# A change to a kernel

A Trainium2 kernel in raw Bass. Each change is traced through the code before it is run; then its result is given, and at the end why.

## The inputs

From the reference program:

~~~python
kernel_name = 'mk_sandwich_d1_jaxref_r8_2d8a92'
~~~

The reference program's inputs, by name, type and shape:

~~~text
L0_attn_x: float32 [2, 1024, 128]
L0_attn_w_in: float32 [384, 128]
L0_attn_kernel_offsets: float32 [16, 16]
L0_attn_kernel_amplitudes: float32 [16, 16]
L0_attn_kernel_sharpness: float32 [16, 16]
L0_ffn_ln1_w: float32 [128]
L0_ffn_ln1_b: float32 [128]
L0_ffn_w_qkv: float32 [128, 384]
L0_ffn_w_proj: float32 [128, 128]
L0_ffn_ln2_w: float32 [128]
L0_ffn_ln2_b: float32 [128]
L0_ffn_gate_w: float32 [128, 8]
L0_ffn_gate_b: float32 [8]
L0_ffn_w1: float32 [8, 128, 512]
L0_ffn_w2: float32 [8, 512, 128]
~~~

## The kernel

This version passes the check below. Parts that the changes do not touch are left out, as marked.

~~~python
import concourse.bass as bass
from concourse import mybir
from contextlib import ExitStack
import numpy as np
def sandwich_kernel(nc, x, w_in, offsets, amplitudes, sharpness, ln1_w, ln1_b, w_qkv, w_proj,
                    ln2_w, ln2_b, gate_w, gate_b, w1, w2, out):
    fp32, bf16 = mybir.dt.float32, mybir.dt.bfloat16
    ALU, ACT, AX = mybir.AluOpType, mybir.ActivationFunctionType, mybir.AxisListType
    B, L, D = x.shape
    P = 128
    T = B * L
    TT = T // P
    H = offsets.shape[0]
    NK = offsets.shape[1]
    DH = D // H
    SCALE = float(np.float32(1.0) / np.sqrt(np.float32(DH)))
    EPS = 1e-5
    E, _, HID = w1.shape
    HC = HID // P
    U = B * H
    QB = L // P
    N = 512
    G = T // N
    TG = N // P
    LEAST = -3.0e38
    PAIRS = H // 2
    KR = 7 * DH
    QK_DMAS = 8
    HP = P // 2
    UB = 8
    TAW = 2 * L - P
    SKW = 2 * L - 32
    VM = 32
    NS = (T - E) // P + E
# ... lines 35 to 38 left out
    qp_dram = [nc.dram_tensor(f"q_parts{a}", (H, DH, 3, T), bf16, kind="Internal").ap() for a in range(2)]
    kp_dram = [nc.dram_tensor(f"k_parts{a}", (H, 3, DH, T), bf16, kind="Internal").ap() for a in range(2)]
    maxima_dram = nc.dram_tensor("maxima_rows", (2, 3 * QB, P), bf16, kind="Internal").ap()
    bias_dram = nc.dram_tensor("bias_rows", (H, 2 * L), fp32, kind="Internal").ap()
    bp_dram = nc.dram_tensor("bias_parts", (H, 3, 2 * L), bf16, kind="Internal").ap()
    with ExitStack() as ctx:
# ... lines 45 to 56 left out
        bias_tab = tables[:, 0:2 * TAW].rearrange("p (s c) -> p s c", s=2)
        more_rows = sb("more_rows", [P, 2, 2, T], bf16)
        skew = feat[:, :].bitcast(bf16).rearrange("p (s c) -> p s c", s=2)
        no_use = [y_res[:, n * TG:(n + 1) * TG, :].rearrange("p t d -> p (t d)").bitcast(bf16) for n in range(2)]
        q_ring = [q_rows[:, 0], q_rows[:, 1], more_rows[:, 0, 0], more_rows[:, 0, 1]]
        k_ring = [k_rows[:, 0], k_rows[:, 1], more_rows[:, 1, 0], more_rows[:, 1, 1]]
        prob_mem = sb("prob_mem", [P, 2 * QB * L])
# ... lines 64 to 66 left out
        bias_row = prob_mem[:, 6144:6144 + N]
        bias_rest = prob_mem[:, 6144 + N:6144 + 2 * N]
        bias_parts = prob_mem[:, 7168:7168 + 3 * N // 2].bitcast(bf16).rearrange("p (t n) -> p t n", t=3)
# ... lines 70 to 72 left out
        at = [0]
        def inside(n):
            at[0] += n
            return prob_mem[:, at[0] - n:at[0]]
# ... lines 77 to 82 left out
        assert at[0] <= 2 * QB * L
        v_ring = sb("v_ring", [P, 2, TT, VM])
        o_ring = sb("o_ring", [P, 2, L // 4])
# ... lines 86 to 95 left out
        amp_sel = sb("amp_sel", [P, 2, VM])
        ident = sb("ident", [P, P])
        ident_b = sb("ident_b", [P, P], bf16)
# ... lines 99 to 106 left out
        flip = sb("flip", [96, 32], bf16)
        unit_max = sb("unit_max", [P, 2, QB])
        max_rest = sb("max_rest", [P, 2, QB])
        max_parts = sb("max_parts", [P, 2, 3 * QB], bf16)
        max_rows = sb("max_rows", [3 * QB, 2, P], bf16)
# ... lines 112 to 114 left out
        before = sb("before", [P, P], bf16)
# ... lines 116 to 142 left out
        bank = ctx.enter_context(nc.psum_tensor("bank", [P, 8, N], fp32))
        SA = [bank[:, 0:2, :], bank[:, 2:4, :]]
        SB = [bank[:, 4 + n, :] for n in range(3)]
        AV = bank[:, 7, 0:L // 4]
        LAST_OUT = bank[:, 4, 0:2 * P]
        def spread_ap(ap, *dims):
            return bass.AP(ap.tensor, ap.offset, [list(ap.ap[0])] + [list(d) for d in dims])
# ... lines 150 to 166 left out
        bias_stored = sem("bias_stored")
# ... lines 168 to 186 left out
        v_evac = [sem(f"v{a}_evac") for a in range(2)]
        parts_stored = [sem(f"parts{a}_stored") for a in range(2)]
        first_loaded = [sem(f"first{a}_loaded") for a in range(2)]
        qk_loaded = [[sem(f"qk{a}_loaded{s}") for s in range(4)] for a in range(2)]
        bias_split = sem("bias_split")
        bias_parts_stored = sem("bias_parts_stored")
        skew_loaded = [sem(f"skew_loaded{s}") for s in range(2)]
        tab_loaded = [sem(f"tab_loaded{s}") for s in range(2)]
        sa_done = [sem(f"sa{a}_done") for a in range(2)]
        max_done = [sem(f"max{a}_done") for a in range(2)]
        sb_done = [sem(f"sb{a}_done") for a in range(2)]
        exp_done = [sem(f"exp{a}_done") for a in range(2)]
# ... lines 199 to 203 left out
        unit_scaled = [sem(f"unit{a}_scaled") for a in range(2)]
        split_step = [sem(f"split{a}_step") for a in range(2)]
        max_t_mm = [sem(f"max{a}_t_mm") for a in range(2)]
        max_copied = [sem(f"max{a}_copied") for a in range(2)]
# ... lines 208 to 233 left out
        out_ready = sem("out_ready")
        out_stored = sem("out_stored")
        past_wait_dve = sem("past_wait_dve")
        past_wait_pool = sem("past_wait_pool")
        ACT_TILES = (1, 2, 2, 1, 1, 2)
        def act_tiles_before(n):
            return G * sum(ACT_TILES[:n])
        def dve_tiles_before(n):
            return n * TT - act_tiles_before(n)
        def norm_group_out(eng, n, g):
            eng.wait_ge(ln_out_dve, dve_tiles_before(n) + (g + 1) * (TG - ACT_TILES[n]))
# ... lines 245 to 261 stand in the diff
        def _(sp):
            x_tiles = x.rearrange("b (t p) d -> p (b t) d", p=P)
            for g in range(G):
                sp.dma_start(x_res[:, g * TG:(g + 1) * TG, :], x_tiles[:, g * TG:(g + 1) * TG, :]).then_inc(x_loaded[g], 16)
                if g == 0:
                    for n, v in enumerate((offsets, amplitudes, sharpness)):
                        sp.dma_start(bias_par[:, n, :], v.rearrange("(t h) k -> (h k) t", t=2)).then_inc(bias_loaded, 16)
            sp.dma_start(w_in_nat[:], w_in.rearrange("(c p) d -> p c d", p=P)).then_inc(w_in_loaded, 16)
            sp.dma_start(w_qkv_sb[:], w_qkv.rearrange("d (c n) -> d c n", c=3)).then_inc(weights_loaded, 16)
            sp.dma_start(w_proj_sb[:], w_proj).then_inc(weights_loaded, 16)
            sp.dma_start(gate_w_sb[:], gate_w).then_inc(weights_loaded, 16)
            sp.dma_start(gate_b_sb[:], bass.AP(gate_b.tensor, gate_b.offset, [[0, P], [1, E]])).then_inc(weights_loaded, 16)
            for n, v in enumerate((ln1_w, ln1_b, ln2_w, ln2_b)):
                sp.dma_start(ln_par[:, n:n + 1], v.rearrange("(d o) -> d o", o=1)).then_inc(weights_loaded, 16)
            def store_bias():
                sp.wait_ge(bias_out, 1)
                for c in range(4):
                    sp.dma_start(bias_dram[:, c * N:(c + 1) * N], bias_row[VM * c:VM * c + H, :]).then_inc(bias_stored, 16)
            def store_parts(a, groups):
                for g in groups:
                    cols = slice(g * N, (g + 1) * N)
                    sp.wait_ge(part_lo[a], 2 * g + 1)
                    sp.dma_start(qp_dram[a][:, :, :, cols].rearrange("h d t n -> (h d) t n"),
                                 parts[:, 0, :, cols]).then_inc(parts_stored[a], 16)
                    sp.wait_ge(part_lo[a], 2 * g + 2)
                    for t in range(3):
                        sp.dma_start(kp_dram[a][:, t, :, cols], parts[:, 1, t, cols]).then_inc(parts_stored[a], 16)
                    if a == 0 and g == 0:
                        store_bias()
# ... lines 291 to 297 stand in the diff
                    ring = (q_ring, k_ring)[s][slot]
                    one = (qp_dram, kp_dram)[s][a][bass.ds(h, 1), 0, 0, lo:hi]
                    pairs = ([[0, 2], [T, 3 * DH]], [[T, 2 * DH], [0, 3]])[s]
                    last = (qp_dram[a][bass.ds(h, 1), :, 0, lo:hi], kp_dram[a][bass.ds(h, 1), 2, :, lo:hi])[s]
                    for f in range(2):
                        sp.dma_start(ring[f * HP:f * HP + 6 * DH, lo:hi],
                                     bass.AP(one.tensor, one.offset, pairs + [[1, hi - lo]])).then_inc(loaded, 16)
                        sp.dma_start(ring[f * HP + 6 * DH:f * HP + KR, lo:hi],
                                     last.rearrange("o d n -> (o d) n")).then_inc(loaded, 16)
            def first_rows(a):
                store_parts(a, range(G // 2))
# ... lines 309 to 322 stand in the diff
                             w2[e].rearrange("(c p) d -> p c d", p=P)).then_inc(moe_loaded, 16)
# ... lines 324 to 338 stand in the diff
                sp.dma_start(maxima_dram[ul % 2], max_rows[:, ul % 2, :]).then_inc(mrow_stored[a], 16)
                sp.wait_ge(mrow_stored[a], 16 * (u + 1))
                maxima = maxima_dram[ul % 2].rearrange("(p q) c -> p (q c)", p=3)
                for f in range(2):
# ... lines 343 to 369 stand in the diff
                    body(i)
                body(U // UB - 1, last=True)
            stage(0)
            first_rows(1)
            rows_of(1, 1, 1, qk_loaded[1][1])
            stage(1)
            token_tiles = tokens_dram.rearrange("(t p) d -> p t d", p=P)
            for g in range(G):
                norm_group_out(sp, 4, g)
                sp.dma_start(token_tiles[:, g * TG:(g + 1) * TG, :], norm[:, g * TG:(g + 1) * TG, :]).then_inc(tokens_stored, 16)
            sp.wait_ge(y_scattered, 16 * NS)
# ... lines 381 to 389 left out
        def _(pool):
            steps = [0]
            def chain(ins):
                steps[0] += 1
                ins.then_inc(pool_step, 1)
                pool.wait_ge(pool_step, steps[0])
            nc.gpsimd.iota(rel_pos, [[-1, 2 * L]], base=L - 1, channel_multiplier=0,
# ... lines 397 to 400 left out
            nc.gpsimd.tensor_copy(ident_b[:], ident[:]).then_inc(ident_ready, 1)
            nc.gpsimd.memset(eps_col[:], EPS).then_inc(ident_ready, 1)
            chain(nc.gpsimd.memset(amp_sel[:], 1.0))
            chain(nc.gpsimd.affine_select(out=amp_sel[:], in_=amp_sel[:], compare_op=ALU.is_ge, fill=0.0, base=0,
                                          pattern=[[P, 2], [-NK, VM]], channel_multiplier=1))
            nc.gpsimd.affine_select(out=amp_sel[:], in_=amp_sel[:], compare_op=ALU.is_ge, fill=0.0,
                                    base=NK - 1, pattern=[[-P, 2], [NK, VM]], channel_multiplier=-1).then_inc(mask_ready, 1)
            pool.wait_ge(ident_ready, 2)
            pool.wait_ge(mask_ready, 1)
            for rows in (32, 96):
                chain(nc.gpsimd.memset(k_rows[rows:rows + 32], -1.0))
                chain(nc.gpsimd.memset(more_rows[rows:rows + 32, 1], -1.0))
# ... lines 413 to 415 left out
            chain(nc.gpsimd.memset(flip[:], 0.0))
            for n in range(3):
                chain(nc.gpsimd.affine_select(out=flip[:], in_=flip[:], compare_op=ALU.not_equal, fill=1.0,
# ... lines 419 to 430 left out
            for dst, pattern, base, per_row in ((tile_start, [[P, NS + 1]], 0, 0), (tile_no, [[1, NS]], 0, 0),
                                                (next_tile_no, [[1, TT]], 1, 0), (row_no, [[0, 1]], 0, 1),
                                                (col_no, [[1, P]], 0, 0), (spare_no, [[P, NS]], P + T, 1)):
                chain(nc.gpsimd.iota(dst[:], pattern, base=base, channel_multiplier=per_row,
                                     allow_small_or_imprecise_dtypes=True))
            pool.sem_inc(moe_consts_ready, 1)
            def v_of(a, h, slot, wait):
                if wait:
                    pool.wait_ge(av_done[a], B * (h - 1))
                pool.sem_inc(past_wait_pool, 1)
                nc.gpsimd.tensor_copy(v_ring[:, slot, :, 0:DH],
                                      v_nat[:, :, bass.ds(h * DH, DH)]).then_inc(v_ready[a], 1)
            pool.wait_ge(bias_out, 1)
            nc.gpsimd.tensor_copy(bias_parts[:, 0, :], bias_row).then_inc(bias_split, 1)
            pool.wait_ge(bias_split, 1)
            nc.gpsimd.tensor_tensor(bias_rest, bias_row, bias_parts[:, 0, :], ALU.subtract).then_inc(bias_split, 1)
            pool.wait_ge(bias_split, 2)
            nc.gpsimd.tensor_copy(bias_parts[:, 1, :], bias_rest).then_inc(bias_split, 1)
            pool.wait_ge(bias_split, 3)
            nc.gpsimd.tensor_tensor(bias_parts[:, 2, :], bias_rest, bias_parts[:, 1, :], ALU.subtract).then_inc(bias_split, 1)
            def split_maxima(a, u, slot):
                pool.wait_ge(max_done[a], QB * (u + 1))
                m, r = unit_max[:, slot, :], max_rest[:, slot]
                hi, mid, lo = (max_parts[:, slot, n * QB:(n + 1) * QB] for n in range(3))
# ... lines 455 to 461 left out
            def stage(a):
                pool.wait_ge(v_evac[a], G)
                if a:
                    pool.wait_ge(av_done[0], U)
                split_maxima(a, 0, 0)
                split_maxima(a, 1, 1)
                def body(i, first=False, last=False):
                    for ul in range(UB):
                        if ul % 2 == 0:
                            v_of(a, 4 * i + ul // 2, (ul // 2) % 2, not (first and ul < 4))
                        if not (last and ul >= UB - AU):
                            split_maxima(a, UB * i + ul + AU, ul % 2)
                body(0, first=True)
                with pool.Fori(1, U // UB - 1) as i:
                    body(i)
                body(U // UB - 1, last=True)
            stage(0)
            def add_odd_groups(dst, wait, added):
                for g in range(1, G, 2):
                    ts = slice(g * TG, (g + 1) * TG)
                    wait(g)
                    nc.gpsimd.tensor_tensor(dst[:, ts, :], dst[:, ts, :], norm[:, ts, :], ALU.add).then_inc(added, 1)
# ... lines 484 to 486 left out
            def gather(j):
                if j >= 4:
                    pool.wait_ge(slot_t_mm, j - 3)
                nc.gpsimd.indirect_dma_start(out=slot_rows[:, j % 4, :], out_offset=None, in_=tokens_dram,
                                             in_offset=bass.IndirectOffsetOnAxis(ap=gather_u[:, j:j + 1], axis=0)
# ... lines 492 to 497 left out
            for j in range(NS):
                pool.wait_ge(y_ready, j + 1)
                nc.gpsimd.indirect_dma_start(out=moe_dram, out_offset=bass.IndirectOffsetOnAxis(ap=token_u[:, j:j + 1], axis=0),
# ... lines 501 to 505 left out
        def _(act):
            def norm_part(n, src, dst):
# ... lines 508 to 510 left out
                for g in range(G):
                    for t in range((g + 1) * TG - ACT_TILES[n], (g + 1) * TG):
                        nc.scalar.activation(dst[:, t, :], src[:, t, :], ACT.Identity, scale=rstd[:, t:t + 1],
                                             bias=shift_by[:, t:t + 1]).then_inc(ln_out_act, 1)
            def projections(a):
                for g in range(G):
                    cols = slice(g * N, (g + 1) * N)
# ... lines 518 to 523 left out
                    nc.scalar.copy(v_nat[:, g * TG:(g + 1) * TG, :],
                                   bank[:, g, :].rearrange("p (t d) -> p t d", t=TG)).then_inc(v_evac[a], 1)
# ... lines 526 to 532 left out
            act.wait_ge(ident_ready, 2)
            norm_part(0, x_res, norm)
            act.wait_ge(w_t_mm, 1)
            nc.scalar.copy(w_in_t[:].rearrange("p c d -> p (c d)"), bank[:, 4, 0:3 * D]).then_inc(w_t_ready, 1)
            act.wait_ge(sharp_ready, 2)
            for t in range(2):
                act.wait_ge(bias_sq, t + 1)
                nc.scalar.activation(bias_e[:, t, :], bias_e[:, t, :], ACT.Exp,
                                     scale=neg_sharp[:, t:t + 1]).then_inc(bias_exp, 1)
            def evacuate(a, u, slot, wait):
                act.wait_ge(av_done[a], u + 1)
                if wait:
# ... lines 545 to 552 stand in the diff
                            act.wait_ge(av_done[a], u - 1)
# ... lines 554 to 567 stand in the diff
            norm_part(2, x_res, y_res)
            norm_part(3, y_res, norm)
            projections(1)
            stage(1)
            norm_part(4, y_res, norm)
            for g in range(G // 2):
                act.wait_ge(tp_done, 3 * G + g + 1)
                nc.scalar.activation(feat[:, g * N:(g + 1) * N], bank[:, g, :], ACT.Identity, scale=ln_par[:, 2:3],
                                     bias=ln_par[:, 3:4]).then_inc(feat_ready, 1)
            def four_tiles(i, first=False, tiles=4):
                for n in range(tiles):
# ... lines 579 to 585 left out
            with act.Fori(1, BODIES - 1) as i:
# ... lines 587 to 590 left out
        def _(dve):
# ... lines 592 to 595 left out
            def norm_stats(n, src, before=None):
                for t in range(TT):
                    if before and t % TG == 0:
                        before(t // TG)
                    nc.vector.bn_stats(stats[:, t, :], src[:, t, :]).then_inc(ln_stats, 1)
# ... lines 601 to 603 left out
            def norm_apply(n, src, dst, then=None, then_groups=range(G)):
# ... lines 605 to 609 left out
                for g in range(G):
                    for t in range(g * TG, (g + 1) * TG - ACT_TILES[n]):
                        nc.vector.tensor_scalar(dst[:, t, :], src[:, t, :], meanvar[:, t, 0:1], rstd[:, t:t + 1],
# ... lines 613 to 620 left out
            for t in range(2):
                ins = nc.vector.tensor_scalar(amp_sel[:, t, :], amp_sel[:, t, :], bias_par[:, 1, t:t + 1], None, ALU.mult)
            ins.then_inc(amp_ready, 1)
            def feature_major(a, par=None, groups=range(G), banks=G, ready=feat_ready):
                for g in groups:
                    dve.wait_ge(tp_done, a * G + g + 1)
                    dst, src = feat[:, g * N:(g + 1) * N], bank[:, g % banks, :]
                    if par is None:
                        nc.vector.tensor_copy(dst, src).then_inc(ready, 1)
                    else:
                        nc.vector.tensor_scalar(dst, src, ln_par[:, par:par + 1], ln_par[:, par + 1:par + 2],
                                                ALU.mult, ALU.add).then_inc(ready, 1)
            def projections(a):
                for g in range(G):
                    cols = slice(g * N, (g + 1) * N)
# ... lines 636 to 646 left out
                        dve.wait_ge(bias_mm, 1)
                        nc.vector.tensor_copy(bias_row, bank[:, 3, :]).then_inc(bias_out, 1)
            feature_major(0)
            projections(0)
            def scale_unit(a, u, h, b, slot, out):
                out_t = out.rearrange("p (s c m) -> p c s m", s=2, c=4)
                dve.wait_ge(unit_t_mm[a], u + 1)
                dve.sem_inc(past_wait_dve, 1)
                nc.vector.reciprocal(recip[:, slot], out_t[:, :, :, DH]).then_inc(unit_recip[a], 1)
                dve.wait_ge(unit_recip[a], u + 1)
                dve.sem_inc(past_wait_dve, 1)
# ... lines 658 to 666 stand in the diff
                    bias = bass.AP(tab.tensor, tab.offset, [list(tab.ap[0]), [-1, L]])
                    nc.vector.tensor_tensor_reduce(out=no_use[qb % 2], in0=scores, in1=bias, scale=1.0, scalar=LEAST, op0=ALU.add,
# ... lines 669 to 688 stand in the diff
                        done = last and ul >= UB - AU
                        if a == 0 and ul % B == 0 and not done:
# ... lines 691 to 704 stand in the diff
                body(U // UB - 1, last=True)
            stage(0)
            def last_units(g):
                if g == G // 2:
                    scale_unit(0, U - 1, H - 1, 1, 1, LAST_OUT)
                dve.wait_ge(unit_scaled[0], U - 1 if g < G // 2 else U)
            norm_stats(1, norm, last_units)
            def add_x(g, ts):
                nc.vector.tensor_tensor(x_res[:, ts, :], x_res[:, ts, :], norm[:, ts, :], ALU.add).then_inc(x_added[0], 1)
            norm_apply(1, norm, norm, add_x, range(0, G, 2))
            norm_stats(2, x_res, lambda g: dve.wait_ge(x_added[g % 2], g // 2 + 1))
# ... lines 716 to 723 left out
            def add_projection(g):
                if g == G // 2:
                    scale_unit(1, U - 1, H - 1, 1, 1, LAST_OUT)
# ... lines 727 to 736 left out
            def chain(ins):
                n[0] += 1
                ins.then_inc(gate_step, 1)
# ... lines 740 to 788 left out
            def weights(i, n, first):
                j = 4 * i + n
                e = dve.value_load(expert_u[0:1, bass.ds(j, 1)], min_val=0, max_val=E - 1)
# ... lines 792 to 794 left out
                nc.vector.tensor_copy(w_ring[:, n, :], w_moe[:, bass.ds(e, 1), :].rearrange("p o w -> p (o w)")).then_inc(w_ready, 1)
            def result(i, n):
# ... lines 797 to 799 left out
                nc.vector.tensor_copy(slot_y[:, bass.ds(j, 1), :].rearrange("p o d -> p (o d)"),
# ... lines 801 to 809 left out
            def four_tiles(i, first=False, last=False):
                for n in range(LAST if last else 4):
                    if not (last and n + 1 >= LAST):
                        features(i + (n + 1) // 4, (n + 1) % 4)
                    if not (last and n + 2 >= LAST):
# ... lines 815 to 817 left out
                    elif not first:
# ... lines 819 to 823 left out
            with dve.Fori(1, BODIES - 1) as i:
                four_tiles(i)
            four_tiles(BODIES - 1, last=True)
# ... lines 827 to 838 left out
        def _(pe):
            pe.wait_ge(ident_ready, 1)
            pe.wait_ge(w_in_loaded, 16)
            for c in range(3):
                ins = nc.tensor.transpose(bank[:, 4, c * D:(c + 1) * D], w_in_nat[:, c, :], ident[:])
            ins.then_inc(w_t_mm, 1)
            def keep_warm(n):
                for _ in range(n):
                    nc.tensor.matmul(bank[:, 6, :], ident_b[:], spread_ap(ident_b[:, :], [0, N // P], [1, P]), start=True, stop=True)
            def transposes(a, src, wait):
                for g in range(G):
                    wait(g)
                    for tt in range(TG):
                        ins = nc.tensor.transpose(bank[:, g, tt * P:(tt + 1) * P], src[:, g * TG + tt, :], ident[:])
                    ins.then_inc(tp_done, 1)
            def bias_rows():
# ... lines 855 to 857 left out
                for t in range(2):
                    for c in range(4):
                        ins = nc.tensor.matmul(bank[VM * c:VM * (c + 1), 3, :], amp_sel[:, t, :],
                                               bias_e[:, t, c * N:(c + 1) * N],
                                               start=(t == 0), stop=(t == 1), tile_position=(0, VM * c))
                ins.then_inc(bias_mm, 1)
            def projections(a, wq, wk, wv):
                for g in range(G):
                    cols = slice(g * N, (g + 1) * N)
# ... lines 867 to 875 left out
                    for tt in range(TG):
                        t = g * TG + tt
                        ins = nc.tensor.matmul(bank[:, g, tt * P:(tt + 1) * P], feat[:, t * P:(t + 1) * P], wv,
                                               start=True, stop=True)
                    ins.then_inc(v_mm[a], 1)
# ... lines 881 to 885 left out
            def to_natural(a, u, slot, out):
                pe.wait_ge(o_ready[a], u + 1)
                for half in range(2):
                    ins = nc.tensor.transpose(out[:, half * P:(half + 1) * P], o_ring[:, slot, half * P:(half + 1) * P], ident[:])
                ins.then_inc(unit_t_mm[a], 1)
            def scores_a(slot, head_slot, b, qb, f):
                rows = slice(f * HP, f * HP + KR)
                return nc.tensor.matmul(SA[slot][:, f, :], q_ring[head_slot][rows, b * L + qb * P:b * L + (qb + 1) * P],
                                        k_ring[head_slot][rows, b * L + f * N:b * L + (f + 1) * N], start=True, stop=True)
            def weigh_v(a, ul, kb, last_inc):
                head_slot, b = (ul // B) % 2, ul % B
                W = L // 4
                for c in range(4):
                    ins = nc.tensor.matmul(AV[VM * c:VM * (c + 1), :], v_ring[:, head_slot, b * QB + kb, :],
                                           prob[:, ul % 2, kb, c * W:(c + 1) * W], start=(kb == 0), stop=(kb == QB - 1),
                                           tile_position=(0, VM * c))
                if last_inc:
                    ins.then_inc(av_done[a], 1)
            def before_av(a, i, ul, guard_bank):
                u = 4 * i + ul
                if ul % 2 == 0:
                    pe.wait_ge(v_ready[a], 2 * i + ul // 2 + 1)
                if guard_bank:
# ... lines 909 to 950 stand in the diff
                    for ul in range(UB):
                        u, lu = UB * i + ul, ul + AU
                        done = last and lu >= UB
                        no_max, no_out = last and ul == UB - 1, first and ul < 2
                        pe.wait_ge(mrow_loaded[a][ul % 2], 32 * (4 * i + ul // 2 + 1))
                        if a == 0 and ul % B == 0:
                            pe.wait_ge(skew_loaded[(ul // B) % 2], 16 * (2 * i + ul // (2 * B) + 1))
                        for kb in range(QB):
# ... lines 959 to 986 stand in the diff
                            if kb < 2:
                                if not (first and ul == 0):
                                    pe.wait_ge(exp_done[a], 2 * (QB * (u - 1) + kb + 6) + 2)
                                    weigh_v(a, (ul - 1) % UB, kb + 6, kb == 1)
                            elif kb > 2:
                                if kb == 3:
                                    before_av(a, UB // 4 * i, ul, not (first and ul == 0))
                                pe.wait_ge(exp_done[a], 2 * (QB * u + kb - 2) + 2)
                                for late in range(0 if kb == 3 else kb - 2, kb - 1):
                                    weigh_v(a, ul, late, False)
                body(0, first=True)
                with pe.Fori(1, U // UB - 1) as i:
                    body(i)
                body(U // UB - 1, last=True)
            stage(0)
            pe.wait_ge(exp_done[0], 2 * QB * U)
            for kb in (6, 7):
                weigh_v(0, 3, kb, kb == 7)
            to_natural(0, U - 1, 1, LAST_OUT)
            pe.wait_ge(unit_scaled[0], U)
# ... lines 1007 to 1012 left out
            pe.wait_ge(v_evac[1], G)
            stage(1)
            def output_transposes(groups):
                for g in groups:
                    for tt in range(TG):
                        ins = nc.tensor.transpose(bank[:, g % 2, tt * P:(tt + 1) * P], norm[:, g * TG + tt, :], ident[:])
                    ins.then_inc(tp_done, 1)
            def output_projection(groups):
                for g in groups:
                    pe.wait_ge(feat_ready, 2 * G + g + 1)
                    for tt in range(TG):
                        t = g * TG + tt
                        ins = nc.tensor.matmul(bank[:, 2 + g, tt * P:(tt + 1) * P], feat[:, t * P:(t + 1) * P], w_proj_sb[:],
                                               start=True, stop=True)
                    ins.then_inc(proj_mm, 1)
            pe.wait_ge(unit_scaled[1], U - 1)
            output_transposes(range(G // 2))
            pe.wait_ge(exp_done[1], 2 * QB * U)
            for kb in (6, 7):
                weigh_v(1, 3, kb, kb == 7)
            output_projection(range(G // 2))
            to_natural(1, U - 1, 1, LAST_OUT)
            pe.wait_ge(unit_scaled[1], U)
# ... lines 1036 to 1041 left out
            for t in range(TT):
# ... lines 1043 to 1047 left out
                ins = nc.tensor.matmul(bank[:, 7, t * E:(t + 1) * E], feat[:, t * P:(t + 1) * P], gate_w_sb[:], start=True, stop=True)
            ins.then_inc(gate_mm, 1)
# ... lines 1050 to 1052 left out
            for t in range(TT):
                ins = nc.tensor.matmul(out_tiles_e[:, (t + 1) * E:], ones_b[:], spread_ap(onehot[:, t, :], [0, TT - t], [1, E]),
                                       start=False, stop=(t == TT - 1))
            ins.then_inc(rank_mm, 1)
            pe.wait_ge(numbers_ready, 3)
            for t in range(TT):
                ins = nc.tensor.matmul(bank[:, 7, 0:2 * NS], has_place[:, t, :], numbers[:, t].rearrange("p a j -> p (a j)"),
                                       start=(t == 0), stop=(t == TT - 1))
            ins.then_inc(numbers_mm, 1)
# ... lines 1062 to 1067 left out
            def up(i, n, first):
# ... lines 1069 to 1073 left out
                for c in range(HC):
                    ins = nc.tensor.matmul(bank[:, 2 + n % 2, c * P:(c + 1) * P], w_ring[:, n, c * P:(c + 1) * P],
                                           slot_feat[:, n, :], start=True, stop=True)
                ins.then_inc(up_mm, 1)
            def down(i, n, first):
# ... lines 1079 to 1082 left out
                for c in range(HC):
                    ins = nc.tensor.matmul(bank[:, 4 + n % 2, 0:D], hidden[:, n % 2, c, :],
                                           w_ring[:, n, HID + c * D:HID + (c + 1) * D], start=(c == 0), stop=(c == HC - 1))
                ins.then_inc(down_mm, 1)
            def four_tiles(i, first=False, last=False):
                for n in range(LAST if last else 4):
                    if not (last and n + 1 >= LAST):
# ... lines 1090 to 1093 left out
                    elif not first:
# ... lines 1095 to 1097 left out
            with pe.Fori(1, BODIES - 1) as i:
                four_tiles(i)
            four_tiles(BODIES - 1, last=True)
# ... lines 1101 to 1120 left out
~~~

## The check

Each version is built for the chip and then run in the instruction-level simulator with its race detector on. The run must end, and the outputs must be finite and agree with the reference within bounds. A version can fail by a data race, a semaphore race, a deadlock, NaN or inf, wrong values, a read of memory that it has not written, or a refusal by the build. The simulator fills memory that was never written with NaN and refuses most reads of bytes that still belong to an earlier tile.

## Change 1, to the kernel above

~~~diff
--- before.py
+++ after.py
@@ -245,17 +245,34 @@
             eng.wait_ge(ln_out_act, act_tiles_before(n) + (g + 1) * ACT_TILES[n])
         WARM = 12
         MAX_AT = 2
-        max_t = [SA[n][0:3 * QB, 1, 0:P // 2].bitcast(bf16) for n in range(2)]
         AU = 2
-        def sa_slot(ul, kb):
-            return (ul * (QB + 1) + kb + (kb > MAX_AT)) % 2
-        def out_slot(ul):
-            return (ul * (QB + 1) + MAX_AT + 1) % 2
-        HALVES = 2 * QB * UB
-        def sb_before(n):
-            if n >= 3:
-                return 3
-            return next(d for d in range(1, HALVES) if (HALVES + n - d) % HALVES % 3 == n and n - d < 0)
+        EU = 2 * QB + 1
+        OUT = 2 * MAX_AT + 2
+        def entry(ul, kb, f):
+            return ul * EU + 2 * kb + f + (kb > MAX_AT)
+        def out_entry(ul):
+            return ul * EU + OUT
+        def b_bank(n):
+            n %= EU * UB
+            return SB[n % 3 if n < EU * UB - 1 else 1]
+        def bank_user(n):
+            m = n - 1
+            while b_bank(m) is not b_bank(n):
+                m -= 1
+            ul, r = m // EU, m % EU
+            return ul, (None if r == OUT else r - (r > OUT))
+        def out_of(n):
+            return b_bank(n)[:, 0:2 * P]
+        def max_t(n):
+            return b_bank(n)[0:3 * QB, 2 * P:2 * P + P // 2].bitcast(bf16)
+        def table_of(queue, h, slot, half):
+            row = bias_dram[bass.ds(h, 1), half * HP:half * HP + TAW]
+            src = bass.AP(row.tensor, row.offset, [[1, HP], [1, TAW]])
+            queue.dma_start(bias_tab[half * HP:(half + 1) * HP, slot, :], src).then_inc(tab_loaded[slot], 16)
+        def skew_of(queue, h, slot):
+            row = bp_dram[bass.ds(h, 1), 0, 0:SKW]
+            src = bass.AP(row.tensor, row.offset, [[2 * L, 3], [1, 32], [1, SKW]])
+            queue.dma_start(skew[0:96, slot, 0:SKW], src).then_inc(skew_loaded[slot], 16)
         ctx.enter_context(nc.allow_non_contiguous_dma(reason="head rows and skewed tables"))
         block = ctx.enter_context(nc.Block())
         @block.sync
@@ -291,7 +308,10 @@
                     if a == 0 and g == 1:
                         sp.wait_ge(bias_stored, 16 * 4)
                         for half in range(2):
-                            table_of(0, 0, half)
+                            table_of(sp, 0, 0, half)
+                        sp.wait_ge(bias_split, 4)
+                        for c in range(4):
+                            sp.dma_start(bp_dram[:, :, c * N:(c + 1) * N], bias_parts[VM * c:VM * c + H]).then_inc(bias_parts_stored, 16)
                 sp.wait_ge(parts_stored[a], 16 * 4 * (groups[-1] + 1))
             def rows_of(a, h, slot, loaded, which=(0, 1), lo=0, hi=T):
                 for s in which:
@@ -309,14 +329,6 @@
                 rows_of(a, 0, 0, first_loaded[a], lo=0, hi=L)
                 store_parts(a, range(G // 2, G))
                 rows_of(a, 0, 0, qk_loaded[a][0], lo=L, hi=T)
-            def table_of(h, slot, half):
-                row = bias_dram[bass.ds(h, 1), half * HP:half * HP + TAW]
-                src = bass.AP(row.tensor, row.offset, [[1, HP], [1, TAW]])
-                sp.dma_start(bias_tab[half * HP:(half + 1) * HP, slot, :], src).then_inc(tab_loaded[slot], 16)
-            def skew_of(h, slot):
-                row = bp_dram[bass.ds(h, 1), 0, 0:SKW]
-                src = bass.AP(row.tensor, row.offset, [[2 * L, 3], [1, 32], [1, SKW]])
-                sp.dma_start(skew[0:96, slot, 0:SKW], src).then_inc(skew_loaded[slot], 16)
             def experts_of(e):
                 sp.dma_start(w_moe[:, e, 0:HID], w1[e]).then_inc(moe_loaded, 16)
                 sp.dma_start(w_moe[:, e, HID:2 * HID].rearrange("p (c d) -> p c d", c=HC),
@@ -324,15 +336,6 @@
             sp.wait_ge(ones_ready, 1)
             first_rows(0)
             rows_of(0, 1, 1, qk_loaded[0][1])
-            for half in range(2):
-                table_of(1, 1, half)
-            sp.wait_ge(bias_split, 4)
-            for c in range(4):
-                sp.dma_start(bp_dram[:, :, c * N:(c + 1) * N], bias_parts[VM * c:VM * c + H]).then_inc(bias_parts_stored, 16)
-            sp.wait_ge(bias_parts_stored, 16 * 4)
-            sp.wait_ge(v_evac[0], G)
-            for h in range(2):
-                skew_of(h, h)
             def maxima_of(a, u, ul):
                 sp.wait_ge(max_copied[a], u + 1)
                 head_slot, b = (ul // B) % 4, ul % B
@@ -343,27 +346,20 @@
                     sp.dma_start(q_ring[head_slot][f * HP + KR:f * HP + KR + 3, b * L + f * N:b * L + (f + 1) * N],
                                  maxima[:, f * N:(f + 1) * N]).then_inc(mrow_loaded[a][ul % 2], 16)
             def stage(a):
-                rows_of(a, 2, 2, qk_loaded[a][2])
                 maxima_of(a, 0, 0)
-                rows_of(a, 3, 3, qk_loaded[a][3])
                 def body(i, first=False, last=False):
                     for ul in range(UB):
                         u = UB * i + ul
                         hl = ul // B
                         if not (last and ul == UB - 1):
                             maxima_of(a, u + 1, ul + 1)
-                        if not (first and ul < B):
+                        if first and ul < B:
+                            rows_of(a, ul + 2, ul + 2, qk_loaded[a][ul + 2])
+                        elif not (last and ul >= B):
                             if ul % B == 0:
                                 sp.wait_ge(sb_done[a], 2 * QB * u)
-                            if not (last and ul >= B):
-                                rows_of(a, 4 * i + hl + 3, (hl + 3) % 4, qk_loaded[a][(hl + 3) % 4], which=(ul % B,))
-                            if a == 0 and ul % B == 0 and not (last and ul >= UB - B):
-                                skew_of(4 * i + hl + 1, (hl + 1) % 2)
-                        if a == 0 and not (last and ul >= UB - 2 * B):
-                            if ul % B == 0:
-                                sp.wait_ge(max_done[0], QB * (u + B))
-                            table_of(4 * i + hl + 2, hl % 2, ul % B)
-                        if a == 0 and first:
+                            rows_of(a, 4 * i + hl + 3, (hl + 3) % 4, qk_loaded[a][(hl + 3) % 4], which=(ul % B,))
+                        if a == 1 and first:
                             experts_of(ul)
                 body(0, first=True)
                 with sp.Fori(1, U // UB - 1) as i:
@@ -545,8 +541,14 @@
                     act.wait_ge(unit_t_mm[a], u - 1)
                 nc.scalar.copy(o_ring[:, slot, :], AV).then_inc(o_ready[a], 1)
             projections(0)
+            act.wait_ge(bias_stored, 16 * 4)
+            for half in range(2):
+                table_of(act, 1, 1, half)
+            act.wait_ge(bias_parts_stored, 16 * 4)
+            for h in range(2):
+                skew_of(act, h, h)
             def stage(a):
-                def body(i, first=False):
+                def body(i, first=False, last=False):
                     for ul in range(UB):
                         u = UB * i + ul
                         if not (first and ul < 2):
@@ -554,14 +556,23 @@
                         for kb in range(QB):
                             if kb == 2 and not (first and ul < 1):
                                 evacuate(a, u - 1, (ul - 1) % 2, not (first and ul < 3))
+                            if a == 0 and ul % B == 0:
+                                hl = ul // B
+                                if kb == 3 and not (first and ul == 0) and not (last and hl == 3):
+                                    act.wait_ge(sb_done[0], 2 * QB * u)
+                                    skew_of(act, 4 * i + hl + 1, (hl + 1) % 2)
+                                if kb in (4, 6) and not (last and hl >= 2):
+                                    act.wait_ge(max_done[0], QB * (u + B))
+                                    table_of(act, 4 * i + hl + 2, hl % 2, kb // 2 - 2)
                             for half in range(2):
                                 act.wait_ge(sb_done[a], 2 * (QB * u + kb) + half + 1)
                                 nc.scalar.activation(prob[:, ul % 2, kb, half * N:(half + 1) * N],
-                                                     SB[(2 * (QB * ul + kb) + half) % 3],
+                                                     b_bank(entry(ul, kb, half)),
                                                      ACT.Exp).then_inc(exp_done[a], 1)
                 body(0, first=True)
-                with act.Fori(1, U // UB) as i:
+                with act.Fori(1, U // UB - 1) as i:
                     body(i)
+                body(U // UB - 1, last=True)
                 evacuate(a, U - 1, (U - 1) % 2, True)
             stage(0)
             norm_part(1, norm, norm)
@@ -658,9 +669,9 @@
                 nc.vector.tensor_tensor(norm[:, b * QB:(b + 1) * QB, bass.ds(h * DH, DH)].rearrange("p (c s) j -> p c s j", s=2),
                                         out_t[:, :, :, 0:DH], spread_ap(recip[:, slot], [2, 4], [1, 2], [0, DH]),
                                         ALU.mult).then_inc(unit_scaled[a], 1)
-            def block_max(a, u, qb, slot, head_slot, bank_slot):
+            def block_max(a, u, qb, slot, head_slot):
                 dve.wait_ge(sa_done[a], QB * u + qb + 1)
-                scores = SA[bank_slot].rearrange("p a n -> p (a n)")
+                scores = SA[qb % 2].rearrange("p a n -> p (a n)")
                 if a == 0:
                     dve.sem_inc(past_wait_dve, 1)
                     tab = bias_tab[:, head_slot, qb * P + L - 1:qb * P + L]
@@ -669,20 +680,20 @@
                                                    op1=ALU.max, accum_out=unit_max[:, slot, qb:qb + 1]).then_inc(max_done[0], 1)
                 else:
                     nc.vector.tensor_reduce(unit_max[:, slot, qb:qb + 1], scores, AX.X, ALU.max).then_inc(max_done[1], 1)
-            def maxima_out(a, u, slot, bank_slot, stored):
+            def maxima_out(a, u, slot, src, stored):
                 dve.wait_ge(max_t_mm[a], u + 1)
                 if stored:
                     dve.wait_ge(mrow_stored[a], 16 * (u - 1))
-                nc.vector.tensor_copy(max_rows[:, slot, :], max_t[bank_slot]).then_inc(max_copied[a], 1)
+                nc.vector.tensor_copy(max_rows[:, slot, :], src).then_inc(max_copied[a], 1)
             def stage(a):
                 if a == 0:
                     dve.wait_ge(tab_loaded[0], 32)
                 for qb in range(QB):
-                    block_max(a, 0, qb, 0, 0, sa_slot(0, qb))
+                    block_max(a, 0, qb, 0, 0)
                 for qb in range(QB):
-                    block_max(a, 1, qb, 1, 0, sa_slot(1, qb))
+                    block_max(a, 1, qb, 1, 0)
                     if qb == MAX_AT:
-                        maxima_out(a, 0, 0, out_slot(1), False)
+                        maxima_out(a, 0, 0, max_t(2), False)
                 def body(i, first=False, last=False):
                     for ul in range(UB):
                         u, hl = UB * i + ul, (ul + AU) // B
@@ -691,14 +702,14 @@
                             dve.wait_ge(tab_loaded[hl % 2], 32 * (2 * i + hl // 2 + 1))
                         for qb in range(QB):
                             if not done:
-                                block_max(a, u + AU, qb, ul % 2, hl % 2, sa_slot(ul, qb))
+                                block_max(a, u + AU, qb, ul % 2, hl % 2)
                             if qb == MAX_AT:
                                 if not (last and ul == UB - 1):
-                                    maxima_out(a, u + 1, (ul + 1) % 2, out_slot(ul), not (first and ul == 0))
+                                    maxima_out(a, u + 1, (ul + 1) % 2, max_t(out_entry(ul)), not (first and ul == 0))
                                 if not (first and ul < 2):
-                                    scale_unit(a, u - 2, 4 * i + (ul - 2) // 2, ul % 2, ul % 2, SA[out_slot(ul)][:, 0, 0:2 * P])
+                                    scale_unit(a, u - 2, 4 * i + (ul - 2) // 2, ul % 2, ul % 2, out_of(out_entry(ul)))
                     if last:
-                        scale_unit(a, U - 2, H - 1, 0, 0, SA[1 - out_slot(UB - 1)][:, 0, 0:2 * P])
+                        scale_unit(a, U - 2, H - 1, 0, 0, SA[0][:, 0, 0:2 * P])
                 body(0, first=True)
                 with dve.Fori(1, U // UB - 1) as i:
                     body(i)
@@ -909,42 +920,48 @@
                     pe.wait_ge(o_ready[a], u)
             pe.wait_ge(part_rest[0], 2 * G)
             pe.wait_ge(v_evac[0], G)
-            def block_a(a, u, ul, qb, slot, guard, halves=(0, 1)):
+            def block_a(a, u, ul, qb, guard, halves=(0, 1)):
                 if guard:
-                    pe.wait_ge(max_done[a], QB * u + qb - 1 + (qb == MAX_AT + 1))
+                    pe.wait_ge(max_done[a], QB * u + qb - 1)
                 for f in halves:
-                    ins = scores_a(slot, (ul // B) % 4, ul % B, qb, f)
+                    ins = scores_a(qb % 2, (ul // B) % 4, ul % B, qb, f)
                 return ins
-            def maxima_t(a, u, slot, bank_slot):
+            def maxima_t(a, u, slot, dst):
                 pe.wait_ge(split_step[a], 4 * u + 4)
-                nc.tensor.transpose(max_t[bank_slot], max_parts[:, slot, :], ident_b[:]).then_inc(max_t_mm[a], 1)
-            def scores_b(a, u, ul, kb, f, guard):
+                nc.tensor.transpose(dst, max_parts[:, slot, :], ident_b[:]).then_inc(max_t_mm[a], 1)
+            def b_bank_free(a, i, n, first):
+                ul, half = bank_user(n)
+                if first and ul < 0:
+                    return
+                u = UB * i + ul
+                if half is not None:
+                    pe.wait_ge(exp_done[a], 2 * QB * u + half + 1)
+                else:
+                    pe.wait_ge(max_copied[a], u + 2)
+                    if not (first and ul < 2):
+                        pe.wait_ge(unit_scaled[a], u - 1)
+            def scores_b(a, ul, kb, f):
                 rows = slice(f * HP, f * HP + KR + 3)
-                b, n = ul % B, 2 * (QB * ul + kb) + f
-                if guard:
-                    pe.wait_ge(exp_done[a], 2 * (QB * u + kb) + f + 1 - sb_before(n))
-                return nc.tensor.matmul(SB[n % 3], k_ring[ul // B][rows, b * L + kb * P:b * L + (kb + 1) * P],
+                b = ul % B
+                return nc.tensor.matmul(b_bank(entry(ul, kb, f)), k_ring[ul // B][rows, b * L + kb * P:b * L + (kb + 1) * P],
                                         q_ring[ul // B][rows, b * L + f * N:b * L + (f + 1) * N],
                                         start=True, stop=(a == 1))
             def bias_b(ul, kb, f):
                 for c in range(4):
                     at = f * N - kb * P - 32 * c + L - 32
-                    ins = nc.tensor.matmul(SB[(2 * (QB * ul + kb) + f) % 3][32 * c:32 * (c + 1), :], flip[:], skew[0:96, (ul // B) % 2, at:at + N],
+                    ins = nc.tensor.matmul(b_bank(entry(ul, kb, f))[32 * c:32 * (c + 1), :], flip[:], skew[0:96, (ul // B) % 2, at:at + N],
                                            start=False, stop=True, tile_position=(0, 32 * c))
                 ins.then_inc(sb_done[0], 1)
             def stage(a):
                 for qb in range(QB):
                     if qb == 0:
                         pe.wait_ge(first_loaded[a], 16 * QK_DMAS)
-                    block_a(a, 0, 0, qb, sa_slot(0, qb), qb >= 2).then_inc(sa_done[a], 1)
+                    block_a(a, 0, 0, qb, qb >= 2).then_inc(sa_done[a], 1)
                 pe.wait_ge(qk_loaded[a][0], 16 * QK_DMAS)
                 for qb in range(QB):
-                    if qb == MAX_AT + 2:
-                        pe.wait_ge(max_copied[a], 1)
-                    block_a(a, 1, 1, qb, sa_slot(1, qb), True).then_inc(sa_done[a], 1)
+                    block_a(a, 1, 1, qb, True).then_inc(sa_done[a], 1)
                     if qb == MAX_AT:
-                        pe.wait_ge(max_done[a], QB + MAX_AT)
-                        maxima_t(a, 0, 0, out_slot(1))
+                        maxima_t(a, 0, 0, max_t(2))
                 if a == 0:
                     pe.wait_ge(flip_ready, 1)
                 def body(i, first=False, last=False):
@@ -959,28 +976,22 @@
                             if kb == 0 and lu % B == 0 and not done:
                                 pe.wait_ge(qk_loaded[a][(lu // B) % 4], 16 * QK_DMAS * (i + 1 + lu // UB))
                             for f in range(2):
-                                ins = scores_b(a, u, ul, kb, f, not (first and ul == 0 and 2 * kb + f < 3))
+                                b_bank_free(a, i, entry(ul, kb, f), first)
+                                ins = scores_b(a, ul, kb, f)
                                 if a == 1:
                                     ins.then_inc(sb_done[1], 1)
                                 if not done:
-                                    if f == 0 and kb == MAX_AT + 2:
-                                        if not no_max:
-                                            pe.wait_ge(max_copied[a], u + 2)
-                                        if not no_out:
-                                            pe.wait_ge(unit_scaled[a], u - 1)
-                                    ins = block_a(a, u + AU, lu, kb, sa_slot(ul, kb), f == 0, (1 - f,))
+                                    ins = block_a(a, u + AU, lu, kb, f == 0, (1 - f,))
                             if not done:
                                 ins.then_inc(sa_done[a], 1)
                             if kb == MAX_AT:
-                                if not done:
-                                    pe.wait_ge(max_done[a], QB * (u + AU) + MAX_AT)
+                                b_bank_free(a, i, out_entry(ul), first)
                                 if not no_max:
-                                    maxima_t(a, u + 1, (ul + 1) % 2, out_slot(ul))
+                                    maxima_t(a, u + 1, (ul + 1) % 2, max_t(out_entry(ul)))
                                 if not no_out:
-                                    to_natural(a, u - 2, ul % 2, SA[out_slot(ul)][:, 0, 0:2 * P])
+                                    to_natural(a, u - 2, ul % 2, out_of(out_entry(ul)))
                             if last and ul == UB - 1 and kb == QB - 2:
-                                pe.wait_ge(unit_scaled[a], u - 2)
-                                to_natural(a, u - 1, (ul - 1) % 2, SA[1 - out_slot(ul)][:, 0, 0:2 * P])
+                                to_natural(a, u - 1, (ul - 1) % 2, SA[0][:, 0, 0:2 * P])
                             if a == 0:
                                 for f in range(2):
                                     bias_b(ul, kb, f)
~~~

### Trace

1. Hunks in order.
   - Helpers: `max_t`, `sa_slot`, `out_slot` and `sb_before` go. `EU`, `OUT`, `entry`, `b_bank`, `bank_user`, `out_of` and a function `max_t(n)` come. Maxima and output transposes move from SA (banks 0-3) to the SB ring (banks 4-6). `table_of` and `skew_of` take a queue.
   - SP: bias part stores move into `first_rows`, and the skew loads and all table loads but head 0's leave SP. Head rows 2 and 3 load inside the first body. `experts_of` moves to stage 1.
   - ACT: it issues table and skew DMAs, reads `b_bank(entry(...))`, and splits off a last body.
   - DVE: `block_max` uses `SA[qb % 2]`. `maxima_out` and `scale_unit` read the SB ring.
   - PE: `block_a` guards are simplified, `b_bank_free` is added, and the waits on `max_copied` and `unit_scaled` move into it.

2. Sizes. The indexing `(ul // B) % 4`, the eight blocks and the 512-wide halves fit B = 2, QB = 8, UB = 8. So EU = 17, OUT = 6, and one body has 136 entries. `entry(0,2,1)` = 5, `out_entry(0)` = 6, `entry(0,3,0)` = 7. No index is shared. `bank_user` maps r = 7 to half 6, which is correct.

3. Does the ring wrap properly? 136 % 3 = 1, so entry 135 would take bank 0 and be followed by entry 0 in bank 0. `n < EU * UB - 1 else 1` puts 135 in `SB[1]`. Entry 0 then looks back to -3 (133, bank 1), so it continues to -4 (132, bank 0). Entry 1 finds -1 (135, bank 1), and entry 2 finds -2 (134, bank 2). Negative m gives `ul` = -1 through floor division, so u = 8i - 1. The returned objects are the same list items, so `is` works.

4. Ordinary waits. For entry 3 (ul 0, kb 1, f 1; bank 0) the user is entry 0, half 0: `exp_done >= 16u + 1`. ACT increments once per half in the same order, reading `b_bank(entry(ul, kb, half))`. The wait is exact.

5. Prologue: `max_t(2)` is in `SB[2]`. Entry 2 of the first body has user ul = -1, and `if first and ul < 0: return` skips the wait. Can PE overwrite it before DVE copies? PE first waits `mrow_loaded[a][0] >= 32`. SP issues those loads after `max_copied[a] >= 1`, so the copy has finished.

6. SA reuse. `block_a` writes `SA[qb % 2]` after `max_done >= QB * u + qb - 1`. For block k = QB*u+qb, slot parity is k's parity, since QB is even. The last reader is block k-2, whose completion makes the count k-1. The guard is exact. In the last body, `to_natural` into `SA[0]` at kb = 6 comes after the last unit's `mrow_loaded`, whose maxima needed all eight `max_done` counts. Dropping the old `unit_scaled` wait there leaves no earlier tenant in SA.

7. Output entry during ordinary trips. At kb = 2, PE runs `b_bank_free(out_entry(ul))`, `maxima_t(u+1)`, then `to_natural(u-2)`. For ul = 0 the entry is 6, bank 0, whose user is entry 3, half 3: `exp_done >= 16u + 4`. Halves 4 and 5 are in banks 1 and 2, so nothing circular arises. Entry 9 (bank 0) then finds OUT and waits `max_copied >= u + 2`, plus `unit_scaled >= u - 1` from the third unit. DVE performs `maxima_out(u+1)` and `scale_unit(u-2)` after `block_max` at qb = 2, so both counts arrive.

8. Are two engines in one bank there? `max_t` uses columns 256-319 on partitions 0-23, and `out_of` uses columns 0-255 of the same bank. After `max_t_mm`, DVE may copy while PE goes on with `to_natural`, which waits only on `o_ready`. The previous version used half 1 for one and half 0 for the other, which are separate banks. The Trainium skill's PSUM page says TensorE writes and VectorE reads in one bank and quadrant collide even on disjoint columns. From unit 2 on nothing orders this pair. Whether the accesses actually meet depends on timing: the bytes are disjoint, and the copy starts only after the semaphore arrives. This is a possible B.

9. Last body: what follows the final output entry? With ul = 7, `out_entry(7)` = 119 + 6 = 125, bank 125 % 3 = 2. Next come 126 (bank 0), 127 (bank 1) and 128 (bank 2). Entry 128 has r = 9, half 8, so kb = 4, f = 0. `bank_user(128)` steps over 127 and 126 and returns (7, None). The branch is

   `pe.wait_ge(max_copied[a], u + 2)`

   with u = UB*i + 7 and i = U//UB - 1, hence u = U - 1 and the target is U + 1.

10. How many increments does `max_copied[a]` receive? The only printed increment is in `maxima_out`. The prologue gives 1. Each body gives 8, except that the last skips ul = 7 by `if not (last and ul == UB - 1)`, giving 7. The total is 1 + 8*(U/8) - 1 = U. SP's consumer also stops at U: `maxima_of(a, u + 1, ul + 1)` is skipped for the last unit. The removed code guarded this wait with `if not no_max:`. The new helper receives only `first` and has no such exception. Its second wait, `unit_scaled >= U - 2`, can be met.

11. Does anything bypass the wait? In the last body `scores_b` and the preceding `b_bank_free` run for all eight kb whatever `done` says. PE stops before half 8 of unit U - 1. ACT then waits on `sb_done[0]` for that half, and DVE waits in `scale_unit(a, U - 2, ...)` for `unit_t_mm`. No one can make another maxima copy, because PE also skips its transpose under `no_max`. Stage 0 never ends.

12. Remaining loads, briefly. ACT loads head 1's tables after `bias_stored >= 64`, and the skews after `bias_parts_stored >= 64`. At kb = 3 a skew reload waits `sb_done[0] >= 16u`, so the old head's readers are finished. Table reloads wait `max_done[0] >= 8(u + 2)`, which covers both units of that head. The initial skew destination aliases `feat`. ACT's own projection copies precede the DMA issue and wait for the V matmuls, the last printed readers of `feat` before it; part of that code is left out. First-body SP loads fill slots 2 and 3 at ul 0 and 1, before heads 2 and 3 are scored, and ul = 2 onward resumes the ring with head 4.

13. Weighing. Step 8 is an unordered bank share that would be met earlier if its accesses overlap or if the detector tracks banks. Step 9 needs no timing: a target of U + 1 against U increments is missed on every schedule. The certain fault ranks first. The forecast is a hang in stage 0's last unit, with a bank conflict as the main alternative.

Verdict before the run: it deadlocks (chance of passing: 3 in 100).

### Result

The version failed with a data race.

~~~text
PsumBankConflict: PSUM bank conflict (core 0): DVE READ(bank) and the earlier PE WRITE(bank) both use PSUM bank 5, partitions 0-31, and nothing orders them: the earlier instruction is PE instruction #373 and engine DVE is only synchronized with PE instructions through #371.
Prior Instruction I-8300 :  PE Matmult out=[dt.float32@bank_set+2688:[[4096, 128], [1, 128]]] in=[dt.float32@ident_set:[[128, 128], [1, 128]], dt.float32@o_ring_set+128:[[512, 128], [1, 128]]] start_tensor_calc=True stop_tensor_calc=True is_transpose=True tile_size=(128, 128) tile_position=(0, 0)  update:S[unit0_t_mm]++1
Current Instruction I-5181 : DVE TensorCopy wait:S[mrow0_stored]>=32 out=[dt.bfloat16@max_rows_set+128:[[256, 24], [1, 128]]] in=[dt.bfloat16@bank_set+5632:[[8192, 24], [1, 128]]]  update:S[max0_copied]++1
~~~

## Why change 1 failed

Another version passed the same check. Against the failing version:

~~~diff
--- before.py
+++ after.py
@@ -929,7 +929,7 @@
             def maxima_t(a, u, slot, dst):
                 pe.wait_ge(split_step[a], 4 * u + 4)
                 nc.tensor.transpose(dst, max_parts[:, slot, :], ident_b[:]).then_inc(max_t_mm[a], 1)
-            def b_bank_free(a, i, n, first):
+            def b_bank_free(a, i, n, first, last):
                 ul, half = bank_user(n)
                 if first and ul < 0:
                     return
@@ -937,7 +937,8 @@
                 if half is not None:
                     pe.wait_ge(exp_done[a], 2 * QB * u + half + 1)
                 else:
-                    pe.wait_ge(max_copied[a], u + 2)
+                    if not (last and ul == UB - 1):
+                        pe.wait_ge(max_copied[a], u + 2)
                     if not (first and ul < 2):
                         pe.wait_ge(unit_scaled[a], u - 1)
             def scores_b(a, ul, kb, f):
@@ -976,7 +977,7 @@
                             if kb == 0 and lu % B == 0 and not done:
                                 pe.wait_ge(qk_loaded[a][(lu // B) % 4], 16 * QK_DMAS * (i + 1 + lu // UB))
                             for f in range(2):
-                                b_bank_free(a, i, entry(ul, kb, f), first)
+                                b_bank_free(a, i, entry(ul, kb, f), first, last)
                                 ins = scores_b(a, ul, kb, f)
                                 if a == 1:
                                     ins.then_inc(sb_done[1], 1)
@@ -985,11 +986,11 @@
                             if not done:
                                 ins.then_inc(sa_done[a], 1)
                             if kb == MAX_AT:
-                                b_bank_free(a, i, out_entry(ul), first)
+                                b_bank_free(a, i, out_entry(ul), first, last)
+                                if not no_out:
+                                    to_natural(a, u - 2, ul % 2, out_of(out_entry(ul)))
                                 if not no_max:
                                     maxima_t(a, u + 1, (ul + 1) % 2, max_t(out_entry(ul)))
-                                if not no_out:
-                                    to_natural(a, u - 2, ul % 2, out_of(out_entry(ul)))
                             if last and ul == UB - 1 and kb == QB - 2:
                                 to_natural(a, u - 1, (ul - 1) % 2, SA[0][:, 0, 0:2 * P])
                             if a == 0:
~~~

PE issues `maxima_t(a, u + 1, ...)`, whose transpose increments `max_t_mm`, and then `to_natural(a, u - 2, ...)`, which writes the same bank. DVE's `maxima_out` waits for `max_t_mm` (and `mrow_stored`), and nothing in it waits for `to_natural`.

The numbers fit unit 2 of the first body, the first with `to_natural`. `out_entry(2)` = 40 and 40 % 3 = 1, so the bank is `SB[1]`, bank 5. The PE write at fp32 offset 2688 = 2560 + 128 is half 1 of `out_of`. The DVE read at bf16 offset 5632 is fp32 2816 = 2560 + 256, the start of `max_t`. The wait for 32 is 16 * (3 - 1), the copy for unit 3. DVE is ordered through PE #371, while the write is #373. The bytes are disjoint and the bank is shared.

The repair's fourth hunk issues `to_natural` before `maxima_t`. The TensorE page says matmuls complete in program order, so `max_t_mm` then covers both writes. That is a cure.

The deciding rule is in the PSUM page and the message: a PE write and a DVE read must not meet in one bank and quadrant. On a chip overlap raises `PSUM_COLLISION` and the reader mostly gets wrong data. Whether they overlap depends on timing; not run there.

The trace in hindsight. Step 8 found this very pair, "which waits only on `o_ready`", and said nothing orders it, but closed it as "a possible B" that depends on timing. The message reports two uses of bank 5 that "nothing orders", and the result counts this as a data race, so overlap in time did not have to be shown. Step 13 then left open whether the "detector tracks banks", ranked by certainty of the hang and put the last unit of stage 0 above a pair that first arises at unit 2 of the first body. Lack of an ordering edge is itself the same on every schedule, and `no_max, no_out = last and ul == UB - 1, first and ul < 2` shows how early it is met.

Steps 9 to 11 recount correctly: the target is U + 1 against U increments. That hang was not run, because the race stopped the version first. The passing version does not have it: the second hunk adds `if not (last and ul == UB - 1):` before the `max_copied` wait.

To carry over. When two PE results that used separate PSUM banks are moved into one bank, check that each read comes after a wait that covers the last of these PE writes, or that the later write waits for the read, disjoint columns included. Rank a missing order by the first unit that meets it.
